# A change to a kernel

A Trainium2 kernel in raw Bass. Each change is traced through the code before it is run; then its result is given, and at the end why.

## The kernel

This version passes the check below. Parts that the changes do not touch are left out, as marked.

~~~python
import concourse.bass as bass
from concourse import mybir
from collections import namedtuple
from contextlib import ExitStack
F32 = mybir.dt.float32
BF16 = mybir.dt.bfloat16
I32 = mybir.dt.int32
F8 = mybir.dt.float8e4
ALU = mybir.AluOpType
ACT = mybir.ActivationFunctionType
AX = mybir.AxisListType
P = 128
G = 8
U = 4
# ... lines 15 to 18 left out
CHUNKS = 7
# ... lines 20 to 22 left out
RECORD = 35
# ... lines 24 to 27 left out
        self.tiles = self.groups * G
# ... lines 29 to 38 left out
        self.near_groups = self.near_tiles // G
# ... lines 40 to 75 left out
def build(nc, L, src_idx, dst_tiles, dst_groups, x_in, attr, l0_params, l1_params, l2_params,
          l3_params, l1_layers, l2_layers, out):
    D, H, DH = L.dim, L.heads, L.dim // L.heads
    B, NG, NT = L.blocks, L.groups, L.tiles
    ITER = NG // U
    NS, NEAR, FARG = L.strips, L.near_tiles, L.far_groups
    COLS = param_columns(D)
    ROW0 = D + H
    ACCW = D + H + 1
    ctx = ExitStack()
    with ctx:
# ... lines 87 to 101 left out
        ROWS = CHUNKS * SLOTS
        records = scratch("edge_records", (NS * P * ROWS, RECORD), F32)
# ... lines 104 to 111 left out
        ident = sb("ident", [P, P], F32)
# ... lines 113 to 117 left out
        assert B <= 256
# ... lines 119 to 129 left out
        pass_block = sb("pass_block", [1, NG], I32)
# ... lines 131 to 133 left out
        windows = sb("windows", [1, 1], I32)
# ... lines 135 to 144 left out
        stage = sb("stage", [P, B, ROW0], F32)
# ... lines 146 to 157 left out
        kept_row = x_inner_flat[:, B * 3 * H + 3 * NEAR:B * 3 * H + 4 * NEAR].bitcast(I32)
        assert 4 * B * H <= NT and 2 * NT <= B * D // 2 and B * 3 * H + 4 * NEAR <= B * D
# ... lines 160 to 163 left out
        idx_buf = sb("idx_buf", [P, U, G], I32)
        rows_space = sb("rows_buf", [P, U * G * 3 * D], BF16)
        rows_buf = rows_space[:, 0:2 * U * G * ROW0].bitcast(F32).rearrange("p (u g w) -> p u g w", u=U, g=G)
        far_rows = rows_space[:, :].rearrange("p (u g n) -> p u g n", u=U, g=G)
# ... lines 168 to 173 left out
        strip_block = sb("strip_block", [1, NS], I32)
# ... lines 175 to 177 left out
        slice_i = sb("slice_i", [1, 1], I32)
        slices = sb("slices", [1, 1], I32)
# ... lines 180 to 185 stand in the diff
        products_flat = onehot[:, 1, :, :].rearrange("p g e -> p (g e)")
        products = products_flat.rearrange("p (s t d) -> p s t d", s=2, t=G)
# ... lines 188 to 193 left out
        record_buf = [
# ... lines 195 to 226 left out
        rows_flat = rows_space[:, 0:2 * U * G * ROW0].bitcast(F32)
        node_x = rows_flat[:, 0:2 * C * D].rearrange("p (s b d) -> p s b d", s=2, d=D)
        node_t = rows_flat[:, 2 * C * D:4 * C * D].rearrange("p (s j n) -> p s j n", s=2, n=P)
        dst_i = tmp[:, :, :].rearrange("p b d -> p (b d)")[:, 0:NT].bitcast(I32)
        dst_part = x_inner[:, :, :].rearrange("p b d -> p (b d)")[:, 0:NT].bitcast(I32)
# ... lines 232 to 234 left out
        groups_i = stage_flat[0:GP, 0:GR * G * P].bitcast(I32).rearrange("p (r e) -> p r e", r=GR)
        groups_f = acc_flat[0:GP, 0:GR * G * P].rearrange("p (r e) -> p r e", r=GR)
        span = sb("span", [P, 4, max(GR, 2)], F32)
        span_i = sb("span_i", [P, 2, GR], I32)
        base_i = x_inner_flat[:, NT:NT + 3 * NG].bitcast(I32).rearrange("p (n g) -> p n g", n=3)
        span_row = x_inner_flat[:, NT + 3 * NG:NT + 6 * NG].rearrange("p (n g) -> p n g", n=3)
        banks = ps("banks", [P, 8, 512], F32)
        bank = [banks[:, n, :] for n in range(8)]
# ... lines 243 to 251 left out
        s_chunk_x = sem("s_chunk_x")
# ... lines 253 to 266 left out
        s_turn = sem("s_turn")
        s_idx = [sem(f"s_idx{u}") for u in range(U)]
        s_rows = [sem(f"s_rows{u}") for u in range(U)]
# ... lines 270 to 274 left out
        s_hid = sem("s_hid")
        s_act_hid = sem("s_act_hid")
# ... lines 277 to 279 left out
        s_split = sem("s_split")
# ... lines 281 to 290 left out
        s_logit = sem("s_logit")
# ... lines 292 to 326 left out
        with nc.Block() as block:
            @block.sync
            def _(sp):
                sp.dma_start(dst_i, dst_tiles).then_inc(s_load, 16)
                sp.dma_start(groups_i, dst_groups.rearrange("(p r) e -> p r e", r=GR)).then_inc(s_idx[0], 16)
                sp.dma_start(params0, l0_params).then_inc(s_idx[1], 16)
                sp.dma_start(x_outer[:, :, :], x_in.rearrange("(b p) d -> p b d", p=P)).then_inc(s_idx[1], 16)
# ... lines 334 to 339 left out
                sp.wait_ge(s_idx[1], 32)
# ... lines 341 to 370 left out
                def then(instruction):
                    d.add(instruction)
                    dve.wait_ge(s_dve, d.count)
# ... lines 374 to 397 left out
        edge_meta = tmp_flat[:, NT:NT + 3 * NEAR].rearrange("p (t n) -> p t n", n=3)
        edge_row = tmp_flat[:, NT + 3 * NEAR:NT + 4 * NEAR].bitcast(I32)
# ... lines 400 to 410 left out
        before = small[:, at:at + P]
# ... lines 412 to 430 left out
        with nc.Block() as block:
            @block.sync
            def _(sp):
                sp.dma_start(strip_edges, dst_groups[0:L.near_groups, :].rearrange("(s g) e -> s (g e)", s=NS)).then_inc(s_idx[2], 16)
                sp.dma_start(src_near.rearrange("p (g t) -> p g t", t=G),
                             src_idx[0:L.near_groups, :, :].rearrange("g p t -> p g t")).then_inc(s_idx[0], 16)
                sp.dma_start(next_near[0:P - 1, :], dst_tiles[1:P, 0:NEAR]).then_inc(s_idx[1], 16)
                sp.dma_start(next_near[P - 1:P, :], dst_tiles[0:1, 1:NEAR + 1]).then_inc(s_idx[1], 16)
# ... lines 439 to 445 left out
            def _(act):
                act.wait_ge(s_idx[2], 16)
                act.wait_ge(s_idx[0], 16)
                act.wait_ge(s_idx[1], 32)
# ... lines 450 to 480 left out
            def _(dve):
                d = Steps(s_dve)
                def then(instruction):
                    d.add(instruction)
                    dve.wait_ge(s_dve, d.count)
                def by_strip(t):
                    return t.rearrange("p (s t) -> p s t", t=W)
                dve.wait_ge(s_idx[2], 16)
# ... lines 489 to 493 left out
                dve.wait_ge(s_idx[0], 16)
# ... lines 495 to 497 left out
                dve.wait_ge(s_idx[1], 32)
# ... lines 499 to 515 left out
                then(dve.tensor_reduce(out=bad[:, 1:2], in_=strip_f[:, 2, :], op=ALU.max, axis=AX.X))
# ... lines 517 to 519 left out
                then(dve.tensor_copy(edge_meta[:, :, 1], work_i))
# ... lines 521 to 524 left out
                def cells(s):
# ... lines 526 to 528 left out
                    dve.tensor_reduce(out=in_lane[s % 2], in_=in_cell[s % 2][:, :, 1:W + 1], op=ALU.add,
                                      axis=AX.X).then_inc(s_hot, 1)
                def rank(s):
# ... lines 532 to 537 left out
                    then(dve.tensor_reduce(out=rank_f[:, s * W:(s + 1) * W], in_=ranks[s % 2].rearrange("p c t -> p t c"),
                                           op=ALU.add, axis=AX.X))
# ... lines 540 to 545 left out
                then(dve.tensor_reduce(out=bad[:, 2:3], in_=most, op=ALU.max, axis=AX.X))
# ... lines 547 to 561 left out
                then(dve.tensor_tensor(by_strip(edge_row), by_strip(place_f),
# ... lines 563 to 575 left out
                then(dve.tensor_copy(ident_bf[:, :], ident[:, :]))
# ... lines 577 to 579 left out
                then(dve.tensor_scalar(strip_low[:, :], strip_place[:, :], iota_p[:, :], gathered_near[:, :], ALU.is_le, ALU.mult))
                then(dve.tensor_scalar(strip_high[:, :], strip_place[:, :], iota_p[:, :], gathered_near[:, :], ALU.is_gt, ALU.mult))
# ... lines 582 to 587 stand in the diff
        pass_slices = nc.values_load(slices[0:1, 0:1], min_val=1, max_val=L.blocks_used * L.slices,
                                     skip_runtime_bounds_check_because="it is 1 or the number of blocks of every slice")
        pass_cell_slices = nc.values_load(cell_slices[0:1, 0:1], min_val=1, max_val=L.blocks_used * L.cell_slices,
                                          skip_runtime_bounds_check_because="it is 1 or the number of blocks of every slice")
        def each_group(engine, body):
            with engine.Fori(0, ITER - 1) as i:
                for u in range(U):
                    body(i * U + u, i, u, U)
            for u in range(U):
                body((ITER - 1) * U + u, ITER - 1, u, U - 1 - u)
        def of_group(t, g):
            return t[bass.ds(g, 1), :, :].rearrange("o p e -> (o p) e")
        def index_loads(sp, indices, after_rows=None, beside=None):
            for u in range(U):
                sp.dma_start(idx_buf[:, u, :], of_group(indices, u)).then_inc(s_idx[u], 16)
            def body(g, i, u, ahead):
                if beside:
                    beside(g, i, u)
                sp.wait_ge(s_rows[u], (i + 1) * (16 * G))
                if after_rows:
                    after_rows(g, i, u)
                if ahead >= U:
                    sp.dma_start(idx_buf[:, u, :], of_group(indices, g + U)).then_inc(s_idx[u], 16)
            each_group(sp, body)
        def gather(pool, source, slot_rows, wait_free):
            with pool.Fori(0, ITER) as i:
                for u in range(U):
                    pool.wait_ge(s_idx[u], (i + 1) * 16)
                    wait_free(pool, i * U + u, i, u)
                    pool.sem_inc(s_turn, 1)
                    for t in range(G):
                        pool.indirect_dma_start(
                            out=slot_rows(u, t), out_offset=None, in_=source,
                            in_offset=bass.IndirectOffsetOnAxis(ap=idx_buf[:, u, t:t + 1], axis=0),
                        ).then_inc(s_rows[u], 16)
# ... lines 623 to 649 left out
        def sum_group(pe, g, slot, rows, width, hot=None):
# ... lines 651 to 666 left out
        def open_slice(dve, iota_bank, far, keys, inside):
            d = Steps(s_dve)
            tiles = keys[:, 0:far * G]
# ... lines 670 to 699 left out
        def each_strip_pair(engine, body):
            with engine.Fori(0, (NS - 1) // 2) as i:
                for h in range(2):
                    body(i * 2 + h, i, h, True)
            body(NS - 1, (NS - 1) // 2, 0, False)
        def strip_pass(block):
            @block.sync
            def _(sp):
                first = sp.value_load(slice_i[0:1, 0:1], min_val=0, max_val=NG - FARG)
                sp.sem_inc(s_slice, 1)
                def far_indices(g, u):
                    sp.dma_start(idx_buf[:, u, :], of_group(src_idx, first + g)).then_inc(s_idx[u], 16)
# ... lines 712 to 715 left out
                def strip(s, i, h):
                    for k in range(CHUNKS):
                        sp.wait_ge(s_chunk_used, s * CHUNKS + (k + 1))
                        sp.sem_inc(s_turn, 1)
                        sp.dma_start(hot_words[:, k, :], strip_slice(s + 1, k)).then_inc(s_chunk[k], 16)
                with sp.Fori(0, (NS - 3) // 2) as i:
                    for h in range(2):
                        for n in range(2):
                            u = 2 * h + n
                            sp.wait_ge(s_rows[u], (i + 1) * (16 * G))
                            sp.sem_inc(s_turn, 1)
# ... lines 727 to 731 left out
            def _(pool):
                with pool.Fori(0, FARG // U) as i:
                    for u in range(U):
                        pool.wait_ge(s_idx[u], (i + 1) * 16)
                        pool.wait_ge(s_sum, i * U + (u + 1))
                        pool.sem_inc(s_turn, 1)
                        for t in range(G):
                            pool.indirect_dma_start(
                                out=far_rows[:, u, t, :], out_offset=None, in_=table3,
                                in_offset=bass.IndirectOffsetOnAxis(ap=idx_buf[:, u, t:t + 1], axis=0),
                            ).then_inc(s_rows[u], 16)
            @block.scalar
            def _(act):
                def strip(s, i, h, last):
                    for k in range(CHUNKS):
                        for q in range(OPS):
                            width = len(cells_of(k, q)) * 3 * D
                            act.wait_ge(s_cells, s * (CHUNKS * OPS) + (k * OPS + q + 1))
                            act.activation(cell_rows[:, q, 0:width], bank[q][:, 0:width], ACT.Copy).then_inc(s_cells_sb, 1)
                each_strip_pair(act, strip)
            @block.tensor
            def _(pe):
# ... lines 754 to 790 left out
                def strip(s, i, h, ahead):
                    for n in range(N):
                        if n + 3 < N:
                            expand(s, n + 3)
                        elif ahead:
                            expand(s + 1, n + 3 - N)
                        aggregate(s, n, h)
                        if ahead and n in (8, 21):
                            u = 2 * h + (n > 8)
                            far_group(i * U + u, i, u)
                each_strip_pair(pe, strip)
            @block.vector
            def _(dve):
# ... lines 804 to 837 left out
                def strip(s, i, h, ahead):
                    if ahead:
                        for n in range(2):
                            u = 2 * h + n
                            far_onehot(i * U + (u + 2), (u + 2) % U)
                            add_far(i * U + u, u)
                    add_strip(s, h)
# ... lines 845 to 883 left out
        def work(i, pos, tail=False):
# ... lines 885 to 895 left out
            if f is None:
                c = h * CHUNKS + k
                return Work(near=True, s=i * 2 + h, k=k, g=None, u=None, round=None, tiles=CELLS, slot=c % 2, attr=c % 2,
                            loads=i * CHUNKS + (c // 2 + 1), chunk=i * 2 * CHUNKS + c, **common)
            per = L.cell_turn
            return Work(near=False, s=None, k=None, g=i * per + f, u=f % U, round=i * (per // U) + (f // U + 1), tiles=G, slot=f % 2,
                        attr=2 + f % 2, loads=i * (per // 2) + (f // 2 + 1), chunk=None, **common)
        def hybrid_pass(block):
# ... lines 904 to 961 left out
            def _(pool):
                pool.iota(place_numbers, pattern=[[1, P], [0, G]], base=1, channel_multiplier=0,
                          allow_small_or_imprecise_dtypes=True).then_inc(s_pool, 1)
                with pool.Fori(0, HF // U) as i:
                    for u in range(U):
# ... lines 967 to 969 left out
                        for t in range(G):
                            pool.indirect_dma_start(
                                out=edge_rows[:, u, t, :], out_offset=None, in_=table,
                                in_offset=bass.IndirectOffsetOnAxis(ap=idx_buf[:, u, t:t + 1], axis=0),
# ... lines 974 to 1190 left out
        def max_pass(block):
            @block.sync
            def _(sp):
                def keep(g, i, u):
                    sp.dma_start(of_group(spill, g), rows_buf[:, u, :, :].rearrange("p t w -> p (t w)")).then_inc(s_spill[u], 16)
# ... lines 1196 to 1198 left out
            def _(pool):
                gather(pool, table0, lambda u, t: rows_buf[:, u, t, :],
                       lambda e, g, i, u: e.wait_ge(s_split, g * 5 + 5))
            @block.scalar
            def _(act):
                act.sem_inc(s_tr_sb, 2)
                def body(g, i, u, ahead):
                    act.wait_ge(s_tr, g + 3)
                    act.wait_ge(s_bc, g * 4 + (4 * U - 4))
                    act.activation(parts_t[:, u % 2, :], transposed_bank(u % 2), ACT.Copy).then_inc(s_tr_sb, 1)
                each_group(act, body)
            @block.vector
            def _(dve):
                dve.sem_inc(s_acc, 4)
                dve.sem_inc(s_red, 2)
                dve.sem_inc(s_split, 5 * U)
                open_windows(dve, 6)
                def split(g, i, u, n):
# ... lines 1217 to 1219 left out
                    if n == 0:
                        dve.wait_ge(s_rows[u], (i + 1) * (16 * G))
                        dve.wait_ge(s_tr, g + 1)
                        ins = dve.tensor_copy(part(0), a_src)
                    else:
                        dve.wait_ge(s_split, g * 5 + (5 * U + n))
# ... lines 1226 to 1233 left out
                    ins.then_inc(s_split, 1)
                def masks(g, slot):
                    make_onehot(dve, g, not_hot[:, slot, :, :], 6, ALU.not_equal)
                def pair_maxima(g):
                    for k in range(4):
                        dve.wait_ge(s_bc, g * 4 + (4 * U + k + 1))
                        dve.tensor_reduce(
                            out=red[:, 2 * k:2 * k + 2, :],
                            in_=banks[:, 2 * (k % 2):2 * (k % 2) + 2, :].rearrange("p b (h e) -> p b h e", h=H),
                            op=ALU.max, axis=AX.X).then_inc(s_red, 1)
                def take_maximum(g, b, n):
                    if n == 0:
                        dve.wait_ge(s_red, g * 4 + 6)
                        dve.wait_ge(s_acc, g * 2 + 4)
                        dve.tensor_reduce(out=red1[:, :], in_=red[:, :, :].rearrange("p g h -> p h g"),
                                          op=ALU.max, axis=AX.X).then_inc(s_group, 1)
# ... lines 1250 to 1262 left out
                def body(g, i, u, ahead):
                    if ahead >= 2:
                        masks(g + 2, u % 2)
                    b = block_of_group(dve, g)
                    for n in range(5):
                        if n < 3:
                            take_maximum(g, b, n)
                        if ahead >= 2:
                            split(g + 2, i + (u + 2) // U, (u + 2) % U, n)
                    if ahead >= 1:
                        pair_maxima(g + 1)
# ... lines 1274 to 1276 left out
            def _(pe):
                pe.sem_inc(s_bc, 4 * U)
                pe.sem_inc(s_tr, 2)
                def transpose_parts(g, slot):
                    pe.wait_ge(s_split, g * 5 + (5 * U + 5))
# ... lines 1282 to 1302 left out
                def body(g, i, u, ahead):
                    if ahead >= 1:
# ... lines 1305 to 1312 stand in the diff
                with engine.Fori(0, THIRDS) as i:
                    for u in range(U):
# ... lines 1315 to 1317 left out
                with engine.Fori(THIRDS, ITER - 1) as i:
                    for u in range(U):
                        body(i * U + u, i, u, U)
                for u in range(U):
                    body((ITER - 1) * U + u, ITER - 1, u, U - 1 - u)
            @block.sync
            def _(sp):
                def body(g, i, u, ahead):
                    sp.wait_ge(s_msg, g + 1)
                    sp.dma_start(rows_buf[:, u, :, :].rearrange("p t w -> p (t w)"), of_group(spill, g)).then_inc(s_attr[u], 16)
                def record(n, slot, used):
                    sp.wait_ge(s_tr, n + 1)
                    sp.dma_start(attr_buf[:, slot, :, :].rearrange("p a e -> p (a e)"), of_group(attr, n)).then_inc(s_spill[slot], 16)
                each_group_beside(sp, body, record)
            @block.gpsimd
            def _(pool):
                def record(n, slot):
                    pool.wait_ge(s_tr_sb, n + 2)
                    pool.wait_ge(s_split, n * 2 + 2)
                    pool.sem_inc(s_turn, 1)
                    for t in range(G):
                        pool.indirect_dma_start(
                            out=records, out_offset=bass.IndirectOffsetOnAxis(ap=idx_buf[:, slot, t:t + 1], axis=0),
                            in_=record_buf[slot][:, t, :], in_offset=None).then_inc(s_rows[slot], 16)
                for n in range(2):
                    record(n, n + 1)
                with pool.Fori(0, THIRDS) as i:
                    for k in range(3):
                        record(i * 3 + (k + 2), k)
                for slot in range(3):
                    pool.wait_ge(s_rows[slot], (THIRDS + (slot > 0)) * 16 * G)
            @block.scalar
            def _(act):
                act.sem_inc(s_hot_t_sb, 2)
                act.sem_inc(s_tr_sb, 1)
                def copy_hot(g, slot):
                    act.wait_ge(s_hot_t, g + 3)
                    act.wait_ge(s_dst, g + 1)
                    act.activation(onehots_t[:, slot, :, :].rearrange("p t e -> p (t e)"),
                                   bank[slot].bitcast(BF16), ACT.Copy).then_inc(s_hot_t_sb, 1)
                def weights(g, slot):
                    act.wait_ge(s_logit, g * 5 + 15)
# ... lines 1360 to 1365 left out
                def body(g, i, u, ahead):
                    if ahead >= 3:
                        copy_hot(g + 3, (u + 3) % 2)
                    if ahead >= 2:
                        weights(g + 2, u % 2)
                def record(n, slot, used):
                    act.wait_ge(s_tr, n + 4)
                    if used is not None:
                        act.wait_ge(s_rows[slot], used * (16 * G))
                    act.activation(record_buf[slot][:, :, 0:32], bank[5][:, 0:2 * P].rearrange("p (t n) -> p t n", n=32),
                                   ACT.Copy).then_inc(s_tr_sb, 1)
                each_group_beside(act, body, record)
            @block.vector
            def _(dve):
                dve.sem_inc(s_acc, 4)
                dve.sem_inc(s_msg, U)
                dve.sem_inc(s_logit, 10)
# ... lines 1383 to 1392 left out
                def logits(g, i, u, n):
# ... lines 1394 to 1398 left out
                    else:
                        dve.wait_ge(s_logit, g * 5 + (10 + n))
# ... lines 1401 to 1410 left out
                    ins.then_inc(s_logit, 1)
# ... lines 1412 to 1428 left out
                def body(g, i, u, ahead):
                    if ahead >= 3:
                        make_onehot(dve, g + 3, onehots[:, (u + 3) % U, :, :], 4)
                        b_ahead = block_of_group(dve, g + 3)
                    b = block_of_group(dve, g)
                    if ahead >= 1:
                        messages(g + 1, (u + 1) % U)
                    next_i, next_u = i + (u + 2) // U, (u + 2) % U
                    for n in range(5):
                        if ahead >= 2:
                            logits(g + 2, next_i, next_u, n)
                        if n in (0, 2) and ahead >= 3:
                            window_rows(g + 3, (u + 3) % 2, b_ahead, n // 2)
                        if n in (1, 3):
                            add_side(dve, g, b, u % 2, ACCW, n // 2)
                def record(n, slot, used):
                    if used is not None:
                        dve.wait_ge(s_rows[slot], used * (16 * G))
                    dve.tensor_copy(record_buf[slot][:, :, 32:35], kept_meta[:, bass.ds(n * G, G), :]).then_inc(s_split, 1)
                    dve.tensor_copy(idx_buf[:, slot, :], kept_row[:, bass.ds(n * G, G)]).then_inc(s_split, 1)
# ... lines 1449 to 1451 left out
            def _(pe):
# ... lines 1453 to 1463 left out
                def destinations(g, slot):
                    pe.wait_ge(s_hot_t_sb, g + 3)
                    pe.wait_ge(s_window, g * 2 + 2)
                    pe.wait_ge(s_logit, g * 5 + 1)
# ... lines 1468 to 1478 left out
                def body(g, i, u, ahead):
                    if ahead >= 3:
                        transpose_hot(g + 3, (u + 3) % 2, onehots[:, (u + 3) % U, :, :])
                    if ahead >= 1:
                        sums(g + 1, (u + 1) % U)
                    if ahead >= 3:
                        destinations(g + 3, (u + 3) % 2)
# ... lines 1486 to 1498 left out
                def body(i):
                    if summed:
                        pool.wait_ge(s_ln_sum, i * 2 + 2)
                    for slot in range(2):
                        c = i * 2 + slot
                        pool.wait_ge(s_chunk_t, c + 1)
                        pool.sem_inc(s_turn, 1)
                        pool.tensor_copy(node_x[:, slot, :, :], x[:, bass.ds(c * C, C), :]).then_inc(s_chunk_x, 1)
# ... lines 1507 to 1517 left out
        def copy_transposed(act, c, slot, s_used, function=ACT.Copy):
# ... lines 1519 to 1529 left out
                def body(i):
                    for slot in range(2):
                        transpose_chunk(pe, i * 2 + slot, slot)
                    for slot in range(2):
                        c = i * 2 + slot
                        pe.wait_ge(s_chunk_tc, c + 3)
                        pe.wait_ge(s_chunk_o, c + 1)
                        for j in range(C // 2):
                            ins = pe.matmul(bank[4 + slot][:, j * 2 * D:(j + 1) * 2 * D], node_t[:, slot, j, :],
                                            w, start=True, stop=True)
                        ins.then_inc(s_chunk_m, 1)
# ... lines 1541 to 1543 left out
            def body(i):
                for slot in range(2):
                    copy_transposed(act, i * 2 + slot, slot, s_chunk_m, function)
# ... lines 1547 to 1549 left out
            def body(i):
                for slot in range(2):
                    c = i * 2 + slot
                    dve.wait_ge(s_chunk_m, c + 3)
                    op(to[:, bass.ds(c * C, C), 0:D], bank[4 + slot][:, 0:C * D].rearrange("p (b d) -> p b d", d=D),
                       bass.ds(c * C, C)).then_inc(s_chunk_o, 1)
# ... lines 1556 to 1559 left out
        def layer_norm(dve, then, n, x, to, gamma=None, beta=None, signal=None, before=0):
# ... lines 1561 to 1579 left out
        def layer_norm_root(act, n, before=0):
# ... lines 1581 to 1587 left out
            def then(instruction):
                d.add(instruction)
                dve.wait_ge(s_dve, d.count)
            return then
        def split_copies(act, x):
            act.wait_ge(s_ready, 1)
            for q in PIECES:
                act.activation(table_parts[:, q, 0:D], x[:, q, 0:D], ACT.Copy).then_inc(s_part, 1)
            for k, q in enumerate(PIECES):
                act.wait_ge(s_part_rest, k + 1)
                act.activation(table_parts[:, q, D:2 * D], tmp[:, q, :], ACT.Copy).then_inc(s_part, 1)
# ... lines 1599 to 1611 left out
        def first_window(dve, then, far=FARG):
# ... lines 1613 to 1620 left out
        def pipelined(engine, *steps):
            last = max(lag for lag, step in steps)
# ... lines 1623 to 1634 left out
        def store_spans(sp, to, source, takes=1):
# ... lines 1636 to 1645 left out
        with nc.Block() as block:
# ... lines 1647 to 1656 left out
            def _(dve):
                then = chain(dve)
                take_products(dve, stage, lambda o, i, b: dve.tensor_copy(o, i))
                for name, to in (("att_src", stage[:, :, D:D + H]), ("att_dst", dst_rows[:, :, 0:H])):
                    then(dve.tensor_tensor(tmp[:, :, :], whole(stage), over_blocks(COLS["l0"](params0, name)), ALU.mult))
                    then(dve.tensor_reduce(out=to, in_=tmp[:, :, :].rearrange("p b (h c) -> p b h c", h=H),
                                           op=ALU.add, axis=AX.X))
# ... lines 1664 to 1728 left out
        is_dst = acc_flat[:, at:2 * at].bitcast(BF16).rearrange("p (s c j) -> p s c j", s=2, j=CELLS)
        at *= 2
# ... lines 1731 to 1736 stand in the diff
            @block.sync
            def _(sp):
# ... lines 1739 to 1747 stand in the diff
                        sp.wait_ge(s_dst, s * CHUNKS + (k + 3))
                        sp.sem_inc(s_turn, 1)
                        to, of = store_chunk(s, k)
                        sp.dma_start(to, of).then_inc(s_chunk[k], 16)
                        sp.wait_ge(s_tr_sb, s * CHUNKS + (k + 3))
# ... lines 1753 to 1769 stand in the diff
                    sp.wait_ge(s_spill[side], (NS * CHUNKS + 1 - side) // 2 * 16)
            @block.gpsimd
            def _(pool):
                pool.iota(cell_numbers, pattern=[[1, 2 * P], [0, CELLS]], base=0, channel_multiplier=0,
                          allow_small_or_imprecise_dtypes=True).then_inc(s_pool, 1)
                def keys(s, u, loads):
                    meta = [strip_records[:, u, :, 0:CELLS, 32 + n] for n in range(2)]
                    pool.wait_ge(s_attr[u], loads * 16)
                    pool.sem_inc(s_turn, 1)
                    pool.wait_ge(s_group, s * 2)
                    pool.sem_inc(s_turn, 1)
# ... lines 1781 to 1783 left out
                    pool.sem_inc(s_turn, 1)
                    pool.tensor_scalar(cell_keys[:, u, 2, :, :], upper, float(UPPER_ONE - LOWER_ONE), float(LOWER_ONE), ALU.mult, ALU.add)
                    pool.tensor_scalar(upper, upper, -float(P), None, ALU.mult).then_inc(s_window, 1)
# ... lines 1787 to 1809 stand in the diff
                    dve.sem_inc(s_turn, 1)
                    for k in range(CHUNKS):
                        dve.wait_ge(s_dst, s * CHUNKS + (k + 1))
                        dve.sem_inc(s_turn, 1)
# ... lines 1814 to 1816 left out
                        dve.wait_ge(s_chunk[k], s * 16)
                        dve.sem_inc(s_turn, 1)
# ... lines 1819 to 1824 stand in the diff
                        ins = dve.scalar_tensor_tensor(out=to, in0=strip_records[:, u, half, SLOTS - 1, 34:35], scalar=side[:, bass.ds(s, 1)],
                                                       in1=to, op0=ALU.mult, op1=ALU.add)
                        ins.then_inc(s_mult, 1)
                        dve.tensor_tensor(own_share[:, n, bass.ds(s, 1)], strip_records[:, u, half, SLOTS - 1, 34:35], side[:, bass.ds(s, 1)],
# ... lines 1829 to 1841 stand in the diff
                            pe.wait_ge(s_hot_t_sb, s * (2 * CHUNKS) + (2 * k + part + 1))
                            for n, j in enumerate(tiles):
                                for side in range(2):
                                    ins = pe.transpose(bank[part].bitcast(BF16)[:, (2 * n + side) * P:(2 * n + side + 1) * P],
                                                       src_hot[:, k, side * P:(side + 1) * P, j], ident_bf[:, :])
                            ins.then_inc(s_bc, 1)
                        pe.wait_ge(s_chunk_x, s * CHUNKS + (k + 1))
                        pe.wait_ge(s_tr_sb, s * CHUNKS + (k + 1))
# ... lines 1850 to 1856 stand in the diff
                def attributes(s, i, u, k):
                    side = (u + k) % 2
# ... lines 1859 to 1865 stand in the diff
                            act.wait_ge(s_bc, s * (2 * CHUNKS) + (2 * CHUNKS + 2 * k + part + 1))
                            act.wait_ge(s_chunk[k], s * 16)
                            act.sem_inc(s_turn, 1)
# ... lines 1869 to 1875 stand in the diff
        with nc.Block() as block:
            project(block, x_outer, COLS["l1"](params, "W"))
            @block.sync
            def _(sp):
                sp.dma_start(params1, of_group(l1_params, 0)).then_inc(s_load, 16)
# ... lines 1881 to 1914 left out
        with nc.Fori(1, l1_layers) as layer:
            run_windows(strip_pass, pass_slices)
            with nc.Block() as block:
                project(block, x_inner, COLS["l1"](params, "W"), summed=True)
                @block.sync
                def _(sp):
                    sp.wait_ge(s_dve, 1)
                    sp.dma_start(params1, of_group(l1_params, layer)).then_inc(s_load, 16)
# ... lines 1923 to 1938 left out
        with nc.Block() as block:
            project(block, x_inner, COLS["l1"](params, "W"), summed=True)
            @block.sync
            def _(sp):
                sp.wait_ge(s_dve, 1)
                sp.dma_start(params1, of_group(l1_params, l1_layers)).then_inc(s_load, 16)
# ... lines 1945 to 1974 left out
        with nc.Block() as block:
            @block.sync
            def _(sp):
                sp.dma_start(params[:, :], of_group(l2_params, 0)).then_inc(s_load, 16)
# ... lines 1979 to 1984 left out
                def body(i):
                    for slot in range(2):
                        copy_transposed(act, i * 2 + slot, slot, s_chunk_h)
                    for slot in range(2):
                        c = i * 2 + slot
                        act.wait_ge(s_chunk_h, c + 3)
                        act.wait_ge(s_chunk_m, c + 1)
                        act.activation(hidden[:, slot, :], bank[2 + slot], ACT.Identity, bias=p2("b1")).then_inc(s_chunk_b, 1)
# ... lines 1993 to 2001 left out
                def body(i):
                    for slot in range(2):
                        transpose_chunk(pe, i * 2 + slot, slot)
                    for slot in range(2):
                        c = i * 2 + slot
                        pe.wait_ge(s_chunk_tc, c + 3)
                        pe.wait_ge(s_chunk_b, c + 1)
                        for n in range(C):
                            ins = pe.matmul(bank[2 + slot][:, n * P:(n + 1) * P], p2("W1")[:, n % 2 * P:(n % 2 + 1) * P],
                                            node_t[:, slot, n // 2, :], start=True, stop=True)
                        ins.then_inc(s_chunk_h, 1)
                    for slot in range(2):
                        c = i * 2 + slot
                        pe.wait_ge(s_chunk_l, c + 1)
                        pe.wait_ge(s_chunk_o, c + 1)
                        for n in range(C):
                            ins = pe.matmul(bank[6 + slot][:, n * D:(n + 1) * D],
                                            hidden[:, slot, n * P:(n + 1) * P], p2("W2"), start=True, stop=True)
                        ins.then_inc(s_chunk_m, 1)
# ... lines 2021 to 2026 left out
                def body(i):
                    for slot in range(2):
                        c = i * 2 + slot
                        dve.wait_ge(s_chunk_b, c + 3)
                        dve.scalar_tensor_tensor(
                            out=hidden[:, slot, :], in0=hidden[:, slot, :], scalar=0.1,
                            in1=hidden[:, slot, :], op0=ALU.mult, op1=ALU.max).then_inc(s_chunk_l, 1)
                    for slot in range(2):
                        c = i * 2 + slot
                        dve.wait_ge(s_chunk_m, c + 3)
                        dve.tensor_tensor(
                            stage[:, bass.ds(c * C, C), 0:D], bank[6 + slot][:, 0:C * D].rearrange("p (b d) -> p b d", d=D),
                            over_blocks(p2("b2"), D, C), ALU.add).then_inc(s_chunk_o, 1)
# ... lines 2040 to 2106 left out
                def then(instruction):
                    d.add(instruction)
                    dve.wait_ge(s_dve, d.count)
# ... lines 2110 to 2163 left out
                def transpose(j):
                    pe.wait_ge(s_chunk_x, j + 1)
                    pe.wait_ge(s_chunk_tc, j + 1)
                    for n in range(S // 2):
                        ins = pe.transpose(bank[0][:, n * P:(n + 1) * P],
                                           span_x[:, 2 * n:2 * n + 2, :].rearrange("p b d -> p (b d)"), ident[:, :])
                    ins.then_inc(s_chunk_t, 1)
# ... lines 2171 to 2233 left out
        with nc.Block() as block:
            p3 = lambda name: COLS["l3"](params3, name)
            LAST = L.nodes // P
# ... lines 2237 to 2302 left out
def kernel(x, src, dst, edge_attr_32, **w):
# ... lines 2304 to 2306 left out
    x, attr = np.asarray(x), np.asarray(edge_attr_32)
# ... lines 2308 to 2311 left out
    L = Layout(nodes, edges, dim, heads, edge_dim)
# ... lines 2313 to 2367 left out
~~~

## The check

Each version is built for the chip and then run in the instruction-level simulator with its race detector on. The run must end, and the outputs must be finite and agree with the reference within bounds. A version can fail by a data race, a semaphore race, a deadlock, NaN or inf, wrong values, a read of memory that it has not written, or a refusal by the build. The simulator fills memory that was never written with NaN and refuses most reads of bytes that still belong to an earlier tile.

## Change 1, to the kernel above

~~~diff
--- before.py
+++ after.py
@@ -180,6 +180,13 @@
         cell_slices = sb("cell_slices", [1, 1], I32)
         group_at = sb("group_at", [P, L.cell_far], F32)
         assert L.cell_far >= FARG
+        LATE = 27
+        LATE_FROM = L.near_groups - LATE
+        late_at = U * G * ROW0
+        late_meta = rows_space[:, 2 * late_at:2 * late_at + 6 * LATE * G].bitcast(F32).rearrange("p (t n) -> p t n", n=3)
+        late_row = rows_space[:, 2 * late_at + 6 * LATE * G:2 * late_at + 8 * LATE * G].bitcast(I32)
+        late_attr = rows_space[:, 0:8 * P].bitcast(F32).rearrange("p (s a e) -> p s a e", s=2, a=G // 4)
+        assert 2 * late_at + 8 * LATE * G <= U * G * 3 * D
         edge_rows = rows_space[:, 0:2 * U * G * D].bitcast(F32).rearrange("p (u g d) -> p u g d", u=U, g=G)
         group_key = rows_space[:, 2 * U * G * D:2 * U * G * D + L.cell_far * G]
         place_numbers = rows_space[:, 2 * U * G * D + L.cell_far * G:2 * U * G * D + L.cell_far * G + P * G].rearrange("p (e g) -> p e g", g=G)
@@ -582,6 +589,8 @@
                 then(dve.tensor_scalar(strip_mid[:, :], strip_place[:, :], 0.0, gathered_near[:, :], ALU.mult, ALU.add))
                 then(dve.tensor_copy(kept_meta, edge_meta))
                 then(dve.tensor_copy(kept_row, edge_row))
+                then(dve.tensor_copy(late_meta, edge_meta[:, LATE_FROM * G:, :]))
+                then(dve.tensor_copy(late_row, edge_row[:, LATE_FROM * G:]))
         stage_end()
         pass_windows = nc.values_load(windows[0:1, 0:1], min_val=1, max_val=L.blocks_used,
                                       skip_runtime_bounds_check_because="it is 1 or the number of blocks")
@@ -1305,8 +1314,8 @@
                         spread(g + 1, (u + 1) % 2, lambda: transpose_parts(g + 2, u % 2) if ahead >= 2 else None)
                 each_group(pe, body)
         def attention_pass(block):
-            THIRDS = (L.near_groups - 2) // 3
-            assert THIRDS * 3 + 2 == L.near_groups and THIRDS < ITER - 1
+            THIRDS = (LATE_FROM - 2) // 3
+            assert THIRDS * 3 + 2 == LATE_FROM and THIRDS < ITER - 1
             def each_group_beside(engine, body, record):
                 for n in range(2):
                     record(n, n + 1, None)
@@ -1731,6 +1740,18 @@
         cell_keys = acc_flat[:, at:at + 3 * NC].bitcast(BF16).rearrange("p (u n k j) -> p u n k j", u=2, n=3, k=CHUNKS)
         upper = acc_flat[:, at + 3 * NC:at + 4 * NC].rearrange("p (k j) -> p k j", k=CHUNKS)
         LOWER_ONE, UPPER_ONE = 0x0038, 0x3800
+        def each_strip(engine, body):
+            FULL, LAST = (LATE - 3) // 2, NS - 1
+            with engine.Fori(0, FULL) as i:
+                for u in range(2):
+                    body(i * 2 + u, i, u, True, True, True, True)
+            for s in range(2 * FULL, LATE + 1):
+                body(s, s // 2, s % 2, True, s < LATE, s + 1 < LATE, s + 3 < LATE)
+            with engine.Fori((LATE + 1) // 2, (LAST - 2) // 2) as i:
+                for u in range(2):
+                    body(i * 2 + u, i, u, True, False, False, False)
+            for s in range(LAST - 2, NS):
+                body(s, s // 2, s % 2, s < LAST, False, False, False)
         with nc.Block() as block:
             def store_chunk(s, k):
                 return strip_slice(s, k), hot_words[:, k, :]
@@ -1739,9 +1760,13 @@
                 def load(s, u):
                     sp.dma_start(strip_records[:, u, :, :, :].rearrange("p k j n -> p (k j n)"),
                                  records[bass.ds(s * (P * ROWS), P * ROWS), :].rearrange("(p c) n -> p (c n)", p=P)).then_inc(s_attr[u], 16)
+                def late_attributes(n, slot):
+                    sp.dma_start(late_attr[:, slot, :, :].rearrange("p a e -> p (a e)"), of_group(attr, n + LATE_FROM)).then_inc(s_idx[slot], 16)
                 load(0, 0)
+                late_attributes(0, 0)
+                late_attributes(1, 1)
                 load(1, 1)
-                def strip(s, i, u, more):
+                def strip(s, i, u, ahead, scatters, prepares, loads):
                     for k in range(CHUNKS):
                         sp.wait_ge(s_hot_t_sb, s * (2 * CHUNKS) + (2 * k + 4))
                         sp.sem_inc(s_turn, 1)
@@ -1753,17 +1778,25 @@
                         sp.sem_inc(s_turn, 1)
                         sp.dma_start(cell_attr[bass.ds(s, 1), :, k * 2 * P:(k + 1) * 2 * P].rearrange("o p e -> (o p) e"),
                                      attr_buf[:, (u + k) % 2, :, :].rearrange("p a e -> p (a e)")).then_inc(s_spill[(u + k) % 2], 16)
-                    if more:
-                        sp.wait_ge(s_chunk_x, s * CHUNKS + CHUNKS)
+                        if k == 4 and loads:
+                            sp.wait_ge(s_hid, s + 2)
+                            sp.sem_inc(s_turn, 1)
+                            late_attributes(s + 3, 1 - u)
+                    if isinstance(s, int) and s + 2 >= NS:
+                        return
+                    sp.wait_ge(s_chunk_x, s * CHUNKS + CHUNKS)
+                    sp.sem_inc(s_turn, 1)
+                    if scatters and prepares:
+                        sp.wait_ge(s_act_hid, s + 2)
                         sp.sem_inc(s_turn, 1)
-                        sp.wait_ge(s_logit, s + 1)
-                        load(s + 2, u)
-                with sp.Fori(0, (NS - 3) // 2) as i:
-                    for u in range(2):
-                        strip(i * 2 + u, i, u, True)
-                strip(NS - 3, (NS - 3) // 2, 0, True)
-                strip(NS - 2, (NS - 3) // 2, 1, False)
-                strip(NS - 1, (NS - 1) // 2, 0, False)
+                    elif scatters:
+                        sp.wait_ge(s_act_hid, LATE)
+                    else:
+                        for slot in range(2):
+                            sp.wait_ge(s_rows[slot], (LATE + 1 - slot) // 2 * 16 * G)
+                    sp.wait_ge(s_logit, s + 1)
+                    load(s + 2, u)
+                each_strip(sp, strip)
                 for k in range(CHUNKS):
                     sp.wait_ge(s_chunk[k], 16 * NS)
                 for side in range(2):
@@ -1787,23 +1820,42 @@
                     pool.wait_ge(s_window, s + 1)
                     pool.sem_inc(s_turn, 1)
                     pool.tensor_tensor(cell_keys[:, u, 1, :, :], meta[1], upper, ALU.add).then_inc(s_group, 1)
-                def strip(s, i, u, last):
+                def scatter(slot, tiles):
+                    for t in tiles:
+                        pool.indirect_dma_start(
+                            out=records, out_offset=bass.IndirectOffsetOnAxis(ap=idx_buf[:, slot, t:t + 1], axis=0),
+                            in_=record_buf[slot][:, t, :], in_offset=None).then_inc(s_rows[slot], 16)
+                def strip(s, i, u, ahead, scatters, prepares, loads):
                     for k in range(CHUNKS):
                         pool.wait_ge(s_tr, s * CHUNKS + (k + 1))
                         pool.sem_inc(s_turn, 1)
                         pool.tensor_copy(attr_buf[:, 2 + (u + k) % 2, :, :].rearrange("p a (t n) -> p (a t) n", n=32),
                                          strip_records[:, u, k, :, 0:32]).then_inc(s_chunk_x, 1)
-                        if k == 3 and last:
+                        if k == 3 and ahead:
                             keys(s + 1, 1 - u, i + (1 + u))
+                        if scatters:
+                            if k == 0:
+                                pool.wait_ge(s_act_hid, s + 1)
+                                pool.sem_inc(s_turn, 1)
+                                pool.wait_ge(s_split, s * 2 + 2)
+                                pool.sem_inc(s_turn, 1)
+                            scatter(u, range(k, G if k == CHUNKS - 1 else k + 1))
                 keys(0, 0, 1)
-                each_strip_pair(pool, strip)
+                each_strip(pool, strip)
             @block.vector
             def _(dve):
                 dve.wait_ge(s_pool, 1)
                 dve.sem_inc(s_dst, 2)
                 def over_cells(u, n, k, count):
                     return cell_keys[:, u, n, k, :].unsqueeze(1).broadcast_to([P, count, CELLS])
-                def strip(s, i, u, last):
+                def prepare(n, slot, rounds):
+                    if not isinstance(rounds, int) or rounds > 0:
+                        dve.wait_ge(s_rows[slot], rounds * (16 * G))
+                        dve.sem_inc(s_turn, 1)
+                    dve.tensor_copy(record_buf[slot][:, :, 32:35], late_meta[:, bass.ds(n * G, G), :]).then_inc(s_split, 1)
+                    dve.tensor_copy(idx_buf[:, slot, :], late_row[:, bass.ds(n * G, G)]).then_inc(s_split, 1)
+                prepare(0, 0, 0)
+                def strip(s, i, u, ahead, scatters, prepares, loads):
                     dve.wait_ge(s_group, s * 2 + 2)
                     dve.sem_inc(s_turn, 1)
                     dve.wait_ge(s_attr[u], (i + 1) * 16)
@@ -1819,6 +1871,8 @@
                         dve.wait_ge(s_left, s * CHUNKS + (k + 1))
                         dve.sem_inc(s_turn, 1)
                         dve.tensor_tensor(dst_words[:, k, :, :], is_dst[:, (u + k) % 2, :, :], over_cells(u, 2, k, P), ALU.mult).then_inc(s_dst, 1)
+                        if k == 3 and prepares:
+                            prepare(s + 1, 1 - u, i + u)
                     b = dve.value_load(strip_block[0:1, bass.ds(s, 1)], min_val=0, max_val=L.blocks_used - 1)
                     for n, (half, side) in enumerate(((0, strip_low), (1, strip_mid), (0, strip_high))):
                         to = own[:, bass.ds(b + n, 1)]
@@ -1829,13 +1883,23 @@
                                           ALU.mult).then_inc(s_mult, 1)
                     dve.wait_ge(s_mult, s * 6 + 6)
                     dve.sem_inc(s_logit, 1)
-                each_strip_pair(dve, strip)
+                each_strip(dve, strip)
             @block.tensor
             def _(pe):
                 pe.sem_inc(s_hot_t_sb, 2)
                 pe.sem_inc(s_bc, 2 * CHUNKS)
                 pe.sem_inc(s_tr, 2)
-                def strip(s, i, u, last):
+                def prepare(n, slot, landed):
+                    pe.wait_ge(s_idx[slot], landed * 16)
+                    pe.sem_inc(s_turn, 1)
+                    if not isinstance(n, int) or n > 0:
+                        pe.wait_ge(s_act_hid, n)
+                        pe.sem_inc(s_turn, 1)
+                    for a in range(2):
+                        ins = pe.transpose(bank[5][:, a * P:(a + 1) * P], late_attr[:, slot, a, :], ident[:, :])
+                    ins.then_inc(s_hid, 1)
+                prepare(0, 0, 1)
+                def strip(s, i, u, ahead, scatters, prepares, loads):
                     for k in range(CHUNKS):
                         pe.wait_ge(s_hot, s * CHUNKS + (k + 1))
                         for part, tiles in enumerate((range(0, 4), range(4, 7))):
@@ -1850,7 +1914,9 @@
                         for a in range(2):
                             ins = pe.transpose(bank[2 + (u + k) % 2][:, a * P:(a + 1) * P], attr_buf[:, 2 + (u + k) % 2, a, :], ident[:, :])
                         ins.then_inc(s_tr, 1)
-                each_strip_pair(pe, strip)
+                        if k == 1 and prepares:
+                            prepare(s + 1, 1 - u, i + (1 + u))
+                each_strip(pe, strip)
             @block.scalar
             def _(act):
                 act.sem_inc(s_tr_sb, 2)
@@ -1859,7 +1925,16 @@
                     act.wait_ge(s_tr, s * CHUNKS + (k + 3))
                     act.wait_ge(s_spill[side], i * (16 * CHUNKS) + (u * CHUNKS + k) // 2 * 16)
                     act.activation(attr_buf[:, side, :, :].rearrange("p a e -> p (a e)"), bank[2 + side][:, 0:2 * P], ACT.Copy).then_inc(s_tr_sb, 1)
-                def strip(s, i, u, last):
+                def prepare(n, slot, rounds):
+                    act.wait_ge(s_hid, n + 1)
+                    act.sem_inc(s_turn, 1)
+                    if not isinstance(rounds, int) or rounds > 0:
+                        act.wait_ge(s_rows[slot], rounds * (16 * G))
+                        act.sem_inc(s_turn, 1)
+                    act.activation(record_buf[slot][:, :, 0:32], bank[5][:, 0:2 * P].rearrange("p (t n) -> p t n", n=32),
+                                   ACT.Copy).then_inc(s_act_hid, 1)
+                prepare(0, 0, 0)
+                def strip(s, i, u, ahead, scatters, prepares, loads):
                     for k in range(CHUNKS):
                         for part, tiles in enumerate((slice(0, 4), slice(4, 7))):
                             n = tiles.stop - tiles.start
@@ -1869,7 +1944,9 @@
                             act.activation(src_cells[:, k, tiles, :], bank[part].bitcast(BF16)[:, 0:n * 2 * P].rearrange("p (j c) -> p j c", j=n),
                                            ACT.Copy, saturate=False).then_inc(s_hot_t_sb, 1)
                         attributes(s, i, u, k)
-                each_strip_pair(act, strip)
+                        if k == 2 and prepares:
+                            prepare(s + 1, 1 - u, i + u)
+                each_strip(act, strip)
         stage_end()
         def convolution_rows(o, i, b):
             return nc.vector.tensor_tensor(o, i, over_row(dinv[:, b], D, C), ALU.mult)
~~~

### Trace

1. The diff, hunk by hunk.
 - Names: `LATE = 27`, `LATE_FROM`, and `late_meta`, `late_row`, `late_attr` as views of `rows_space`.
 - Edge setup: two DVE copies fill `late_meta` and `late_row`.
 - `attention_pass`: `THIRDS` now counts only groups below `LATE_FROM`.
 - New `each_strip`, with flags ahead, scatters, prepares, loads.
 - Sync: `late_attributes` (adds 16 to `s_idx[slot]`); new waits on `s_hid`, `s_act_hid`, `s_rows` before `load(s + 2, u)`.
 - Pool: `scatter` of 8 tiles per strip into `records` (`s_rows`).
 - DVE: `prepare` writes `record_buf[..., 32:35]` and `idx_buf` (`s_split`).
 - PE: `prepare` transposes `late_attr` into `bank[5]` (`s_hid`).
 - ACT: `prepare` copies `bank[5]` to `record_buf[..., 0:32]` (`s_act_hid`).

2. Do the new views fit? The pair maxima split two 512-column banks "p b (h e)" with h=H; with e=128, H is 4. A transpose of two blocks fills 128 partitions, so D is 64 and ROW0 is 68. `late_at` = 4·8·68 = 2176, so the views start at bf16 element 4352. The end is 4352 + 8·27·8 = 6080, against 4·8·3·64 = 6144. The assert holds. `late_meta` spans 1296 bf16 = 648 f32 = 216 tiles by 3; `late_row` has 432 bf16 = 216 words. `late_attr` takes 1024 bf16 = 512 f32 = 2·2·128, inside the `rows_buf` part.

3. Do `late_meta` and `late_row` survive until the strip stage? `rows_buf`, `node_x` and `node_t` stop at or before element 2·U·G·ROW0 = 4352. `far_rows`, `group_key` and `place_numbers` reach further, but belong to `strip_pass` and `hybrid_pass`, which use the cells this stage builds. Unprinted lines could place another view there; the printed ones do not.

4. Does `attention_pass` still count correctly? The old assert made `near_groups` = 3T+2. Subtracting 27 leaves 3(T−9)+2, so the new assert holds, and its final `s_rows` wait still uses `THIRDS + (slot > 0)`.

5. `each_strip` for LATE = 27: FULL = 12, so the loop covers s = 0..23 with all flags true. The Python range covers 24..27: s = 24 and 25 scatter and prepare, s = 26 scatters only, s = 27 neither. The second loop covers 28..NS−4 and the tail NS−3..NS−1. Every strip appears once provided NS is odd and large enough; NS is in left-out lines.

6. Which late group is prepared where? PE runs `prepare(0, 0, 1)` first, and in strip s at k == 1 `prepare(s + 1, 1 - u, i + (1 + u))`. The needed loads are:
 - n=0, slot 0: `s_idx[0]` ≥ 16;
 - n=1 (s=0): slot 1, `s_idx[1]` ≥ 16;
 - n=2 (s=1, i=0, u=1): slot 0, `s_idx[0]` ≥ 32;
 - n=3 (s=2, i=1, u=0): slot 1, `s_idx[1]` ≥ 32;
 - n=4: slot 0, `s_idx[0]` ≥ 48.
So each slot needs one load per prepared group, in the order 0, 2, 4 and 1, 3, 5.

7. Which late groups does sync load? Before the strips: `late_attributes(0, 0)` and `late_attributes(1, 1)`. In strip s at k == 4, after `sp.wait_ge(s_hid, s + 2)`: `late_attributes(s + 3, 1 - u)`. For s=0 that is n=3 in slot 1; for s=1, n=4 in slot 0; for s=23, n=26. The set is 0, 1, 3, 4, ..., 26. Group 2 is absent. Is it loaded elsewhere? The sync body of this block is printed completely, and neither the preamble nor `strip` has another call. The other engines' printed code in this block has no increment of `s_idx`.

8. Strip 0 by hand. PE prepares n=0 (`s_idx[0]` = 16), so `s_hid` = 1. ACT waits for `s_hid` ≥ 1, writes and sets `s_act_hid` = 1. DVE's two copies set `s_split` = 2. Pool's k == 0 waits (`s_act_hid` ≥ 1, `s_split` ≥ 2) pass. PE at k == 1 of strip 0 needs `s_idx[1]` ≥ 16 and `s_act_hid` ≥ 1, both met, giving `s_hid` = 2. Sync at k == 4 has `s_hid` ≥ 2, and loads n=3 into slot 1. `s_idx[1]` becomes 32. ACT's and DVE's `prepare(1, 1, 0)` skip the row wait, since... the rounds value needs checking next.

9. Correction to step 8: rounds is `i + u`, with i the loop register rather than an int, so the wait is emitted; at i=0, u=0 it is ≥ 0 and passes. Before `load(2, 0)` sync waits `s_act_hid` ≥ 2, which `prepare(1)` supplies. Strip 0 completes.

10. Strip 1 by hand. PE at k == 1 waits `s_idx[0]` ≥ 2·16 = 32. Slot 0 has received only n=0, so the value is 16. The next increment of `s_idx[0]` is sync's n=4 at k == 4 of strip 1, which comes after `sp.wait_ge(s_hid, 1 + 2)`. `s_hid` reaches 3 only by PE's `prepare(2)`, the instruction that is waiting. PE waits for sync and sync for PE.

11. Could a leftover count in `s_idx[0]` save it? Sync's `s_attr[u]` in `attention_pass` also rises by 16 per group, yet this stage counts `s_attr[u]` from `(i + 1) * 16`, and `s_rows` likewise from zero, so the stage presumes zeroed semaphores after `stage_end()`. A residue is not something the printed code provides. If `prepare(2)` did pass, it would transpose n=0's attributes again, which would be wrong values.

12. Is anything met sooner? Slot 0's `record_buf` and `idx_buf` are written before the first scatter, and the scatter waits for both writers. `bank[5]` is rewritten only after `s_act_hid` ≥ n, and differs from banks 0 to 3 that the stage visibly uses. The PE operands are f32 in SBUF with an f32 output in PSUM, which is legal. The scatter beside `load(s + 2)` touches other strips' rows if the late groups lie in strips past 28; NS is not printed, so that stays open but comes after strip 1 at the earliest as a certain fault.

13. Weighing: the missing load of late group 2 is met on every schedule in strip 1. PE stops at `s_idx[0]` ≥ 32, then sync at `s_hid` ≥ 3, and ACT, DVE and Pool starve behind them. The open question over `records` is only possible. The forecast is a deadlock.

Verdict before the run: it deadlocks (chance of passing: 3 in 100).

### Result

The version deadlocked.

~~~text
DeadlockException: Deadlock detected!
simulate(): machine quiescent with 6 timeline(s) still parked — deadlock:
  Core 0: PE waits for SP, SP waits for ACT, ACT waits for PE.
  The program has branches, so an instruction said to be still to come may never run.
  Core 0: PE is stuck at I-8844 (EventSemaphore, just before kernel.py:1899): s_idx0 (Sem125) is 16 and must be >= 32. SP I-5568 (DMACopy, kernel.py:1764) would add 16, but comes 29 instructions after I-5501, where SP is stuck; 20 more instructions would add to it.
  Core 0: SP is stuck at I-5501 (EventSemaphore, just after kernel.py:1779): s_hot_t_sb (Sem158) is 20 and must be >= 22. ACT I-10448 (Activation, kernel.py:1944) adds 1 on each pass of its loop, and ACT is stuck in that loop at I-10629; 153 more instructions would add to it.
  Core 0: ACT is stuck at I-10629 (EventSemaphore, just before kernel.py:1944): s_bc (Sem153) is 32 and must be >= 33. PE I-8593 (Matmult, kernel.py:1909) adds 1 on each pass of its loop, and PE is stuck in that loop at I-8844; 153 more instructions would add to it.
  Core 0: PL is stuck at I-6563 (EventSemaphore, just before kernel.py:1832): s_tr (Sem150) is 11 and must be >= 12. PE I-8606 (Matmult, kernel.py:1915) adds 1 on each pass of its loop, and PE is stuck in that loop at I-8844; 76 more instructions would add to it.
  Core 0: DVE is stuck at I-7096 (TensorTensor, kernel.py:1868): s_bc (Sem153) is 32 and must be >= 34. PE I-8593 (Matmult, kernel.py:1909) adds 1 on each pass of its loop, and PE is stuck in that loop at I-8844; 153 more instructions would add to it.
~~~

## Trying a fix

Steps 7 and 10 found it: late group 2 is never loaded. PE at I-8844 is its `prepare(2)`, with `s_idx0` at 16 of 32; SP, ACT, Pool and DVE starve behind it. The repair supplies that load into slot 0 once `prepare(0)` has read the slot.

~~~diff
--- before.py
+++ after.py
@@ -1767,4 +1767,7 @@
                 late_attributes(1, 1)
                 load(1, 1)
+                sp.wait_ge(s_hid, 1)
+                sp.sem_inc(s_turn, 1)
+                late_attributes(2, 0)
                 def strip(s, i, u, ahead, scatters, prepares, loads):
                     for k in range(CHUNKS):
~~~

Slot 0 now receives 0, 2, 4 up to 26, 14 loads against a last wait of 14 * 16. The wait for `s_hid` at 1 orders the new load after PE's read of group 0 and after its wait at 16, and `prepare(0, 0, 1)` needs nothing later from sync, so no new cycle arises. The risks left are a race over `records` between late scatters and strip loads, which rests on the unprinted NS, and an unprinted view over the late data. Chance of passing: 82 in 100.

The patched version passed the check.

The run confirms that the added load ends the deadlock and that nothing it hid then fails the check; the patched version was not run on a chip. The patch cures the fault: group 2 is really loaded, after PE has read slot 0. It keeps the whole change, and gives up only that sync's strip loop can start before `s_hid` reaches 1.

## Why change 1 failed

The deciding rule comes from the code: a wait for a count needs an increment that can run without that wait having passed, and none can here. Before the change PE had no wait on `s_idx` in this stage, since `attention_pass` scattered all the near groups. A chip would hang too (not run), since the Trainium skill's page on debugging hangs counts unsatisfiable semaphore waits as a kernel-level cause.

The trace in hindsight. The forecast was right. Steps 6 and 7 decided it, by listing groups needed against groups loaded, and step 10 gave the right PE wait.

Step 13 is false at "then sync at `s_hid` ≥ 3": sync stopped earlier, at k == 2 of strip 1, on `s_hot_t_sb`. Step 10's "PE waits for sync and sync for PE" leaves out ACT, which stands between them in the reported cycle.

The message's value of `s_idx0` settles step 11: no leftover count. Step 3's use of left-out views and step 12's question over `records`, which rested on the unprinted NS, raised nothing in the patched version, so far as the simulator goes.

To carry over. When a change adds a prefetch loop that runs several items ahead, list the items the prologue and the loop load against the items the consumer waits for, slot by slot, and check that the prologue covers every item below the loop's first.
